# A change to a kernel

A Trainium2 kernel in raw Bass. Each change is traced through the code before it is run; then its result is given, and at the end why.

## The inputs

From the reference program:

~~~python
kernel_name = 'mk_lm_tower_d1_tok_ids2048_r4_2ecb7e'
~~~

The reference program's inputs, by name, type and shape:

~~~text
x: int32 [16, 128]
L0_tok_W: float32 [32000, 512]
L0_tok_delta_values: float32 [32768]
L0_tok_token_indices: int32 [64]
L0_attn_w_q: float32 [512, 512]
L0_attn_w_k: float32 [128, 512]
L0_attn_w_v: float32 [128, 512]
L0_attn_w_o: float32 [512, 512]
L0_ffn_gate_weight: float32 [64, 512]
L0_ffn_w_gate: float32 [64, 512, 192]
L0_ffn_w_up: float32 [64, 512, 192]
L0_ffn_w_down: float32 [64, 192, 512]
~~~

## The kernel

This version passes the check below. Parts that the changes do not touch are left out, as marked.

~~~python
from contextlib import ExitStack
import concourse.bass as bass
from concourse import mybir
P = 128
F32 = mybir.dt.float32
BF16 = mybir.dt.bfloat16
I32 = mybir.dt.int32
U32 = mybir.dt.uint32
ALU = mybir.AluOpType
ACT = mybir.ActivationFunctionType
X = mybir.AxisListType.X
EPS = 1e-5
MASK = float(2.0 ** 100)
FAR = float(2 ** 22)
SLOTS = 4
class Chain:
    def __init__(self, eng, sem):
        self.eng, self.sem, self.count = eng, sem, 0
    def mark(self, ins):
        ins.then_inc(self.sem, 1)
        self.count += 1
    def wait(self):
        self.eng.wait_ge(self.sem, self.count)
    def restart(self):
        self.wait()
        self.eng.sem_clear(self.sem)
        self.count = 0
def hold(eng, sem, value, held):
    eng.wait_ge(sem, value)
    eng.sem_inc(held, 1)
def dedup_moe_lm_tower(nc, x, tok_w, tok_delta, tok_idx, w_q, w_k, w_v, w_o, gate_w, w_gate, w_up, w_down, out):
    B, S = x.shape
    VOCAB, D = tok_w.shape
    NTRAIN = tok_idx.shape[0]
    KVD = w_k.shape[0]
    E, _, I = w_gate.shape
    TOPK = 8
    DH = 16
    H = D // DH
    G = KVD // DH
    R = H // G
    C = D // P
    IC, IP = 2, I // 2
    ROWS = B * S
    NCH = ROWS // P + 1
    HALVES = G // 4
    PAIRS = (ROWS * TOPK // P + E) // 2
    TILES = 2 * PAIRS + 8
    assert S == P and C == 4 and R == 4 and G == 8 and H * DH == D
    xn_dram = nc.dram_tensor("xn_rows", (ROWS + P, D), F32).ap()
    y_dram = nc.dram_tensor("y_rows", (ROWS + P, D), F32).ap()
    list_dram = nc.dram_tensor("expert_lists", (NCH * P * E, 2), I32).ap()
    list_rows = list_dram.rearrange("(c r e) t -> r c (e t)", r=P, e=E)
    with ExitStack() as ctx:
        def sb(name, shape, dt=F32):
            return ctx.enter_context(nc.sbuf_tensor(name, shape, dt))
        def sem(name):
            return ctx.enter_context(nc.semaphore(name))
        bank = [ctx.enter_context(nc.psum_tensor(f"bank{i}", [P, 512], F32)) for i in range(8)]
        ident = sb("ident", [P, P])
        earlier = sb("earlier", [P, P])
        earlier_b = sb("earlier_b", [P, P], BF16)
# ... lines 63 to 80 left out
        delta = sb("delta", [NTRAIN, D])
        ids_row_i = sb("ids_row_i", [P, ROWS], I32)
        ids_col_i = sb("ids_col_i", [P, B], I32)
        train_i = sb("train_i", [P, NTRAIN], I32)
# ... lines 85 to 111 left out
        valid_now = sb("valid_now", [P, 1])
        valid = sb("valid", [P, 1])
        trained = sb("trained", [P, P])
        trainedT = sb("trainedT", [NTRAIN, P])
        w_row = sb("w_row", [P, D])
        h = sb("h", [P, D])
        h_next = scratch[:, 0:D]
        xn1 = scratch[:, D:2 * D]
        xn1T = scratch[:, 2 * D:3 * D].rearrange("p (c t) -> p c t", c=C)
        stats = sb("stats", [P, 6])
        mv = sb("mv", [P, 2])
        minus_half = sb("minus_half", [P, 1])
        var_eps = sb("var_eps", [P, 1])
        rstd = sb("rstd", [P, 1])
        xn = sb("xn", [P, D])
        xnT = sb("xnT", [P, C, P])
        q_pad = sb("q_pad", [P, HALVES, R, 4, 32])
        k_pad = sb("k_pad", [P, HALVES, 4, 32])
        v_aug = sb("v_aug", [P, G, DH + 1])
        qT = sb("qT", [P, HALVES, R, P])
        kT = sb("kT", [P, HALVES, P])
        negmax = sb("negmax", [P, G, R])
        probs = sb("probs", [P, 2, R, P])
        probsT = sb("probsT", [P, 2, R, P])
        rden = sb("rden", [P, H])
        attn = sb("attn", [P, H, DH])
        h2 = sb("h2", [P, D])
        lmax = sb("lmax", [P, 1])
        lexp = sb("lexp", [P, E])
        lsum = sb("lsum", [P, 1])
        lrec = sb("lrec", [P, 1])
        score = sb("score", [P, E])
        top = sb("top", [P, TOPK])
        top_i = sb("top_i", [P, TOPK], U32)
        top_f = sb("top_f", [P, TOPK])
        topsum = sb("topsum", [P, 1])
        toprec = sb("toprec", [P, 1])
        is_e = sb("is_e", [P, TOPK, E])
        picked = sb("picked", [P, TOPK, E])
        mask = sb("mask", [P, E])
        mask_b = sb("mask_b", [P, E], BF16)
        rank = sb("rank", [P, E])
        taken = sb("taken", [P, E])
        rank_k = sb("rank_k", [P, TOPK])
# ... lines 156 to 200 left out
        reps_ready = sem("reps_ready")
        held = sem("held")
        dve_steps = sem("dve_steps")
        act_steps = sem("act_steps")
        pool_steps = sem("pool_steps")
        pick_ready = sem("pick_ready")
        rec_psum = sem("rec_psum")
        id_ready = sem("id_ready")
        row_gathered = sem("row_gathered")
        trained_ready = sem("trained_ready")
        trainedT_psum = sem("trainedT_psum")
        trainedT_ready = sem("trainedT_ready")
        delta_psum = sem("delta_psum")
        var_ready = sem("var_ready")
        rstd_ready = sem("rstd_ready")
        xn1_ready = sem("xn1_ready")
        xn1T_psum = sem("xn1T_psum")
        xn1T_ready = sem("xn1T_ready")
        q_psum = sem("q_psum")
        kv_psum = sem("kv_psum")
        q_ready = sem("q_ready")
        kv_ready = sem("kv_ready")
        h_ready = sem("h_ready")
        qkT_psum = sem("qkT_psum")
        qkT_ready = sem("qkT_ready")
        scores_psum = sem("scores_psum")
        max_ready = sem("max_ready")
        probs_ready = sem("probs_ready")
        probsT_psum = sem("probsT_psum")
        probsT_even = sem("probsT_even")
        probsT_odd = sem("probsT_odd")
        attn_psum = sem("attn_psum")
        attn_ready = sem("attn_ready")
        attnT_psum = sem("attnT_psum")
        attnT_ready = sem("attnT_ready")
        proj_psum = sem("proj_psum")
        xn2_ready = sem("xn2_ready")
        xn2T_psum = sem("xn2T_psum")
        xn2T_ready = sem("xn2T_ready")
        logits_psum = sem("logits_psum")
        lmax_ready = sem("lmax_ready")
        lexp_ready = sem("lexp_ready")
        mask_ready = sem("mask_ready")
        rank_psum = sem("rank_psum")
        list_ready = sem("list_ready")
# ... lines 246 to 277 left out
        PREP = 12
        block = ctx.enter_context(nc.Block())
        @block.sync
        def _(sp):
            sp.sem_inc(rows_stored, 16)
            sp.sem_inc(h2_stored, 16)
            sp.dma_start(ids_col_i[:, :], x.rearrange("b s -> s b"), allow_slow_non_contiguous=True).then_inc(ids_in, 16)
            sp.dma_start(ids_row_i[:, :], x.rearrange("(o b) s -> o (b s)", o=1).broadcast_to([P, ROWS])).then_inc(ids_in, 16)
            sp.dma_start(train_i[:, :], tok_idx.rearrange("(o n) -> o n", o=1).broadcast_to([P, NTRAIN])).then_inc(ids_in, 16)
            sp.dma_start(delta_nat[:, :, :], tok_delta.rearrange("(c p n) -> p c n", c=C, p=P)).then_inc(weights_in, 16)
# ... lines 288 to 298 left out
            def load_expert(e, s):
                sp.dma_start(wgu[:, s, 0, :], gate_v[e]).then_inc(slot_in[s], 16)
                sp.dma_start(wgu[:, s, 1, :], up_v[e]).then_inc(slot_in[s], 16)
                sp.dma_start(wdn[:, s, :], down_v[e]).then_inc(slot_in[s], 16)
            for s in range(SLOTS):
                load_expert(s, s)
            sp.wait_ge(ntiles_ready, 1)
            ntiles = sp.value_load(ntiles_i[0:1, 0:1], min_val=1, max_val=B)
            sp.wait_ge(pads_written, 48)
            with sp.Fori(0, ntiles) as n:
                sp.wait_ge(h2_ready, n + 1)
                sp.dma_start(y_dram[bass.ts(n, P), :], h2[:, :]).then_inc(h2_stored, 16)
                sp.wait_ge(xn2_ready, n + 1)
                sp.dma_start(xn_dram[bass.ts(n, P), :], xn[:, :]).then_inc(rows_stored, 16)
            def landed(turn, s):
                sp.wait_ge(slot_in[s], turn * 48)
                sp.sem_inc(expert_in, 1)
# ... lines 316 to 332 left out
        def _(pool):
# ... lines 334 to 336 left out
            iota = nc.gpsimd.iota
            kw = dict(allow_small_or_imprecise_dtypes=True)
            steps.mark(nc.gpsimd.memset(ones[:, :], 1.0))
            steps.mark(nc.gpsimd.memset(ones_b[:, :], 1.0))
# ... lines 341 to 354 left out
            steps.mark(iota(pad_list[:, :, 0], [[0, E]], base=ROWS, channel_multiplier=1))
            steps.mark(nc.gpsimd.affine_select(out=ident[:, :], in_=ones[:, :], compare_op=ALU.is_equal, fill=0.0,
                                               base=0, pattern=[[-1, P]], channel_multiplier=1))
            steps.mark(nc.gpsimd.affine_select(out=earlier[:, :], in_=ones[:, :], compare_op=ALU.is_gt, fill=0.0,
# ... lines 359 to 367 left out
            pool.wait_ge(ntiles_ready, 1)
            ntiles = pool.value_load(ntiles_i[0:1, 0:1], min_val=1, max_val=B)
            def gather_rows(t):
                hold(pool, id_ready, t + 1, held)
                nc.gpsimd.indirect_dma_start(w_row[:, :], None, tok_w, bass.IndirectOffsetOnAxis(ap=id_i[:, 0:1], axis=0),
                                             bounds_check=VOCAB - 1, oob_is_err=False).then_inc(row_gathered, 16)
            def inverse_root(k):
                pool.wait_ge(var_ready, k)
                nc.gpsimd.tensor_tensor(rstd[:, :], var_eps[:, :], minus_half[:, :], ALU.pow).then_inc(rstd_ready, 1)
            def scatter_lists(ks):
                for k in ks:
                    nc.gpsimd.indirect_dma_start(list_flat, bass.IndirectOffsetOnAxis(ap=dest[:, k:k + 1], axis=0),
                                                 list_rec[:, k, :], None, bounds_check=NCH * P * E - 1,
                                                 oob_is_err=False).then_inc(lists_scattered, 16)
            def lists_done(k):
                pool.wait_ge(lists_scattered, k * (16 * TOPK) + 16 * TOPK)
                pool.sem_inc(lists_free, 1)
            gather_rows(0)
            inverse_root(1)
            pool.wait_ge(pads_written, 48)
            with pool.Fori(0, ntiles) as n:
                gather_rows(n + 1)
                inverse_root(n * 2 + 2)
                hold(pool, list_ready, n + 1, held)
                scatter_lists(range(TOPK))
                lists_done(n)
                inverse_root(n * 2 + 3)
            hold(pool, list_ready, ntiles + 1, held)
            scatter_lists(range(TOPK))
            lists_done(ntiles)
            pool.dma_start(lists[:, :, :].rearrange("p (c e) t -> p c (e t)", c=NCH), list_rows).then_inc(in_turn, 16)
            pool.wait_ge(table_ready, 1)
            pairs = pool.value_load(tab_pairs[0:1, 0:1], min_val=1, max_val=PAIRS)
            hold(pool, rows_stored, ntiles * 16 + 16, held)
            hold(pool, h2_stored, ntiles * 16 + 16, held)
            pool.wait_ge(in_turn, 16)
            def column(g):
                return pool.value_load(tab_col[0:1, bass.ds(g, 1)], min_val=0, max_val=NCH * E - 1)
            def gather(g, u):
                c = column(g)
                steps.mark(nc.gpsimd.tensor_copy(gidx[u][:, :], lists[:, bass.ds(c, 1), 0]))
                steps.wait()
                nc.gpsimd.indirect_dma_start(xg[u].rearrange("p a c -> p (a c)"), None, xn_dram,
                                             bass.IndirectOffsetOnAxis(ap=gidx[u][:, 0:1], axis=0),
                                             bounds_check=ROWS + P - 1, oob_is_err=False).then_inc(xg_in[u], 16)
            def scatter(g, u):
                c = column(g)
                steps.mark(nc.gpsimd.tensor_copy(sidx[u][:, :], lists[:, bass.ds(c, 1), 0]))
                steps.wait()
                nc.gpsimd.indirect_dma_start(y_dram, bass.IndirectOffsetOnAxis(ap=sidx[u][:, 0:1], axis=0), y[u],
                                             None, bounds_check=ROWS + P - 1, oob_is_err=True,
                                             compute_op=ALU.add).then_inc(in_turn, 16)
            gather(0, 0)
# ... lines 421 to 425 left out
            with pool.Fori(0, pairs) as m:
                for u in range(2):
                    g = m * 2 + u
                    pool.wait_ge(xgT_psum, g + 2)
                    hold(pool, xg_in[1 - u], m * 16 + 16 + 16 * u, held)
                    gather(g + 3, 1 - u)
                    pool.wait_ge(y_ready, g + 3)
# ... lines 433 to 435 left out
                steps.restart()
            hold(pool, in_turn, pairs * 32 + 16, held)
            for u in range(2):
                hold(pool, xg_in[u], pairs * 16 + 32 - 16 * u, held)
            pool.wait_ge(reps_ready, 1)
            for b in range(B):
# ... lines 442 to 447 left out
        def _(act):
# ... lines 449 to 454 left out
            for i, o in enumerate(outs):
                act.wait_ge(prep_psum, i + 1)
                nc.scalar.copy(o, bank[i % 4][0:o.shape[0], 0:o.shape[1]]).then_inc(prep_out, 1)
            act.wait_ge(ntiles_ready, 1)
            ntiles = act.value_load(ntiles_i[0:1, 0:1], min_val=1, max_val=B)
            def embed_delta(t):
                act.wait_ge(trainedT_psum, t + 1)
                nc.scalar.copy(trainedT[:, :], bank[3][0:NTRAIN, 128:256]).then_inc(trainedT_ready, 1)
            def embed_transposed(t):
                act.wait_ge(xn1T_psum, t + 1)
                nc.scalar.copy(xn1T.rearrange("p c t -> p (c t)"), bank[3][:, :]).then_inc(xn1T_ready, 1)
            def queries(t):
                act.wait_ge(q_psum, t + 1)
                for f in range(HALVES):
                    last = nc.scalar.mul(q_pad[:, f, :, :, 0:DH], bank[2][:, f * 256:f * 256 + 256]
                                         .rearrange("p (i r d) -> p r i d", r=R, d=DH), DH ** -0.5)
                last.then_inc(q_ready, 1)
            def keys_values(t):
                act.wait_ge(kv_psum, t + 1)
                nc.scalar.mul(v_aug[:, :, 0:DH], bank[0][:, KVD:2 * KVD].rearrange("p (g d) -> p g d", d=DH), rec[:, 2:3])
                nc.scalar.mul(v_aug[:, :, DH], ones[:, 0:G], rec[:, 2:3])
                for f in range(HALVES):
                    last = nc.scalar.copy(k_pad[:, f, :, 0:DH], bank[0][:, f * 64:f * 64 + 64]
                                          .rearrange("p (i d) -> p i d", d=DH))
                last.then_inc(kv_ready, 1)
            def transposed_queries(t):
                act.wait_ge(qkT_psum, t + 1)
                nc.scalar.copy(kT[:, :, :].rearrange("p f t -> p (f t)"), bank[2][:, 0:2 * P])
                nc.scalar.copy(qT[:, 0, :, :].rearrange("p r t -> p (r t)"), bank[0][:, :]).then_inc(qkT_ready, 1)
                nc.scalar.copy(h[:, :], h_next).then_inc(h_ready, 1)
            def transposed_probs(n, g):
                act.wait_ge(probsT_psum, n * G + g + 1)
                nc.scalar.copy(probsT[:, 1, :, :].rearrange("p r t -> p (r t)"), bank[5][:, :]).then_inc(probsT_odd, 1)
            embed_delta(0)
            embed_transposed(0)
            queries(0)
            keys_values(0)
            transposed_queries(0)
            with act.Fori(0, ntiles) as n:
                for g in range(G):
                    act.wait_ge(max_ready, n * G + g + 1)
                    if g >= 2:
                        act.wait_ge(probsT_psum, n * G + g - 1)
                    for r in range(R):
                        last = nc.scalar.activation(probs[:, g % 2, r, :], bank[g % 3][:, r * P:(r + 1) * P], ACT.Exp,
                                                    bias=negmax[:, g, r:r + 1])
                    last.then_inc(probs_ready, 1)
                    if g == 0:
                        embed_delta(n + 1)
                    if g % 2 == 0 and g >= 2:
                        transposed_probs(n, g - 1)
                transposed_probs(n, G - 1)
                embed_transposed(n + 1)
                act.wait_ge(attnT_psum, n + 1)
                nc.scalar.copy(xnT[:, :, :].rearrange("p c t -> p (c t)"), bank[4][:, :]).then_inc(attnT_ready, 1)
                queries(n + 1)
                keys_values(n + 1)
                act.wait_ge(xn2T_psum, n + 1)
                nc.scalar.copy(xnT[:, :, :].rearrange("p c t -> p (c t)"), bank[4][:, :]).then_inc(xn2T_ready, 1)
                transposed_queries(n + 1)
                act.wait_ge(lmax_ready, n + 1)
                nc.scalar.activation(lexp[:, :], bank[5][:, 0:E], ACT.Exp, bias=lmax[:, 0:1],
                                     accum_out=lsum[:, 0:1]).then_inc(lexp_ready, 1)
            act.wait_ge(table_ready, 1)
            pairs = act.value_load(tab_pairs[0:1, 0:1], min_val=1, max_val=PAIRS)
            def transposed_rows(g, u):
                act.wait_ge(xgT_psum, g + 1)
                nc.scalar.copy(xgT[u].rearrange("p c t -> p (c t)"), bank[u][:, :]).then_inc(xgT_ready, 1)
            def silu_gate(g, u, after=True):
                if after:
                    act.wait_ge(hid_ready, g)
                act.wait_ge(gu_psum, g + 1)
                nc.scalar.activation(silu[:, :], bank[2 + u][:, 0:I], ACT.Silu).then_inc(silu_ready, 1)
# ... lines 528 to 536 left out
        def _(dve):
            steps = Chain(dve, dve_steps)
            dve.sem_inc(y_ready, 2)
            step, wait = steps.mark, steps.wait
            ts, tt, stt, red = (nc.vector.tensor_scalar, nc.vector.tensor_tensor, nc.vector.scalar_tensor_tensor,
                                nc.vector.tensor_reduce)
            dve.wait_ge(ids_in, 48)
            for raw, ids in ((ids_row_i, scratch), (ids_col_i, ids_col), (train_i, train)):
                step(ts(ids[:, :], raw[:, :], 0.0, float(VOCAB), ALU.is_lt, ALU.mult))
                wait()
                step(tt(ids[:, :], ids[:, :], raw[:, :], ALU.add))
                wait()
                if ids is not train:
                    step(ts(ids[:, :], ids[:, :], float(VOCAB - 1), 0.0, ALU.min, ALU.max))
                    wait()
            dve.wait_ge(consts, 1)
            same_v = same[:, :].rearrange("p (b j) -> p b j", b=B)
            ids_v = scratch[:, :].rearrange("p (b j) -> p b j", b=B)
            step(tt(same_v, ids_v, ids_col[:, :].unsqueeze(2).broadcast_to([P, B, S]), ALU.is_equal))
            wait()
            step(red(times[:, :], same_v, X, ALU.add))
            step(tt(ids_v, same_v, later[:, :].unsqueeze(1).broadcast_to([P, B, S]), ALU.mult))
            wait()
            step(nc.vector.tensor_copy(attrs[:, :, 2], times[:, :]))
            step(red(seen[:, :], ids_v, X, ALU.add))
            wait()
            ts(first[:, :], seen[:, :], 0.0, None, ALU.is_equal).then_inc(first_ready, 1)
            step(nc.vector.tensor_copy(ids_col_i[:, :], ids_col[:, :]))
            wait()
            step(ts(low[:, :], ids_col_i[:, :], 255, None, ALU.bitwise_and))
            step(ts(high[:, :], ids_col_i[:, :], 8, None, ALU.logical_shift_right))
            wait()
            step(nc.vector.tensor_copy(attrs[:, :, 0], high[:, :]))
            step(nc.vector.tensor_copy(attrs[:, :, 1], low[:, :]))
            step(ts(attrs[:, :, 3], col[:, 0:B], 1.0, None, ALU.add))
            dve.wait_ge(ranks_psum, 1)
            step(nc.vector.tensor_copy(rank_in_seq[:, :], bank[7][:, 0:B]))
            step(nc.vector.tensor_copy(distinct[:, :], bank[7][:, 64:64 + B]))
            step(nc.vector.memset(fill[:, 0:1], 0.0))
            wait()
            for b in range(B):
                step(ts(keep[:, b:b + 1], distinct[:, b:b + 1], fill[:, b:b + 1], float(P), ALU.add, ALU.is_le))
                wait()
                step(stt(out=fill[:, b + 1:b + 2], in0=fill[:, b:b + 1], scalar=keep[:, b:b + 1],
                         in1=distinct[:, b:b + 1], op0=ALU.mult, op1=ALU.add))
                wait()
            step(ts(keep[:, :], keep[:, :], -1.0, 1.0, ALU.mult, ALU.add))
            wait()
            step(nc.vector.tensor_tensor_scan(skips[:, :], keep[:, :], zeros[:, 0:B], 0.0, ALU.add, ALU.add))
            wait()
            ins = ts(ntiles_i[0:1, 0:1], skips[0:1, B - 1:B], 1.0, None, ALU.add)
            ins.then_inc(ntiles_ready, 1)
            step(stt(out=offset[:, :], in0=skips[:, :], scalar=float(P), in1=fill[:, 1:B + 1], op0=ALU.mult, op1=ALU.add))
            wait()
            step(tt(offset[:, :], offset[:, :], distinct[:, :], ALU.subtract))
            wait()
# ... lines 593 to 598 left out
            dve.wait_ge(ntiles_ready, 1)
            ntiles = dve.value_load(ntiles_i[0:1, 0:1], min_val=1, max_val=B)
            dve.wait_ge(prep_out, PREP)
            steps.restart()
            def pick_tokens(t):
                tt(pick[:, :, :], first_slot[:, :].unsqueeze(2).broadcast_to([P, B, P]),
                   col[:, 0:P].unsqueeze(1).broadcast_to([P, B, P]), ALU.is_equal).then_inc(pick_ready, 1)
                dve.wait_ge(pick_ready, t + 1)
                step(ts(first_slot[:, :], first_slot[:, :], -float(P), None, ALU.add))
            def embed_ids(t):
                dve.wait_ge(rec_psum, t + 1)
                step(nc.vector.tensor_copy(rec[:, :], bank[3][:, 0:4]))
                wait()
                step(stt(out=id_f[:, :], in0=rec[:, 0:1], scalar=256.0, in1=rec[:, 1:2], op0=ALU.mult, op1=ALU.add))
                wait()
                nc.vector.tensor_copy(id_i[:, :], id_f[:, :]).then_inc(id_ready, 1)
                ts(trained[:, 0:NTRAIN], train[:, :], id_f[:, 0:1], None, ALU.is_equal).then_inc(trained_ready, 1)
            def embed_sequences():
                step(ts(seq_is[:, :], col[:, 1:B + 1], rec[:, 3:4], None, ALU.is_equal))
                step(nc.vector.tensor_copy(valid_now[:, :], valid_next[:, :]))
                wait()
                step(ts(k_pad[:, :, :, DH:32].rearrange("p f i d -> p (f i) d"),
                        seq_is[:, :].unsqueeze(1).broadcast_to([P, G, B]), -1.0, None, ALU.add))
                step(ts(q_pad[:, :, :, :, DH:32].rearrange("p f r i d -> p (f r i) d"),
                        seq_is[:, :].unsqueeze(1).broadcast_to([P, H, B]), MASK, None, ALU.mult))
                step(ts(valid_next[:, :], rec[:, 2:3], 0.0, None, ALU.is_gt))
            def moments(src):
                step(nc.vector.bn_stats(stats[:, :], src))
                wait()
                step(nc.vector.bn_aggr(mv[:, :], stats[:, :]))
                wait()
                ts(var_eps[:, :], mv[:, 1:2], EPS, None, ALU.add).then_inc(var_ready, 1)
            def normalise(dst, src, k, ready):
                dve.wait_ge(rstd_ready, k)
                ts(dst, src, mv[:, 0:1], rstd[:, 0:1], ALU.subtract, ALU.mult).then_inc(ready, 1)
            def embed_rows(t):
                dve.wait_ge(row_gathered, t * 16 + 16)
                dve.wait_ge(delta_psum, t + 1)
                step(tt(h_next, w_row[:, :], bank[3][:, :], ALU.add))
                wait()
                moments(h_next)
            def transposed_queries(t):
                dve.wait_ge(qkT_psum, t + 1)
                nc.vector.tensor_copy(qT[:, 1, :, :].rearrange("p r t -> p (r t)"), bank[1][:, :]).then_inc(qkT_ready, 1)
            def route_mask(k):
                dve.wait_ge(lexp_ready, k + 1)
                step(nc.vector.reciprocal(lrec[:, :], lsum[:, :]))
                wait()
                step(ts(score[:, :], lexp[:, :], lrec[:, 0:1], None, ALU.mult))
                wait()
                step(nc.vector.max(top[:, :], score[:, :]))
                wait()
                step(nc.vector.max_index(top_i[:, :], top[:, :], score[:, :]))
                step(red(topsum[:, :], top[:, :], X, ALU.add))
                wait()
                step(nc.vector.reciprocal(toprec[:, :], topsum[:, :]))
                step(nc.vector.tensor_copy(top_f[:, :], top_i[:, :]))
                wait()
                step(tt(is_e[:, :, :], col[:, 0:E].unsqueeze(1).broadcast_to([P, TOPK, E]),
                        top_f[:, :].unsqueeze(2).broadcast_to([P, TOPK, E]), ALU.is_equal))
                wait()
                step(red(mask[:, :], is_e[:, :, :].rearrange("p k e -> p e k"), X, ALU.add))
                wait()
                ts(mask_b[:, :], mask[:, :], valid[:, 0:1], None, ALU.mult).then_inc(mask_ready, 1)
            def route_lists(k):
# ... lines 664 to 667 left out
                step(tt(picked[:, :, :], is_e[:, :, :], rank[:, :].unsqueeze(1).broadcast_to([P, TOPK, E]), ALU.mult))
                step(ts(far[:, :], valid[:, :], -FAR, FAR, ALU.mult, ALU.add))
                wait()
                step(red(rank_k[:, :], picked[:, :, :], X, ALU.add))
                wait()
                step(stt(out=dest_f[:, :], in0=rank_k[:, :], scalar=float(E), in1=top_f[:, :], op0=ALU.mult, op1=ALU.add))
                wait()
                dve.wait_ge(lists_free, k + 1)
                step(ts(dest[:, :], dest_f[:, :], far[:, 0:1], None, ALU.add))
                step(nc.vector.tensor_copy(list_rec[:, :, 0], my_slot[:, :].broadcast_to([P, TOPK])))
                step(ts(list_rec[:, :, 1].bitcast(F32), top[:, :], toprec[:, 0:1], None, ALU.mult))
                step(nc.vector.tensor_copy(valid[:, :], valid_now[:, :]))
                wait()
                ts(my_slot[:, :], my_slot[:, :], float(P), None, ALU.add).then_inc(list_ready, 1)
            pick_tokens(0)
            embed_ids(0)
            embed_sequences()
            pick_tokens(1)
            embed_rows(0)
            normalise(xn1, h_next, 1, xn1_ready)
            transposed_queries(0)
            dve.wait_ge(kv_ready, 1)
            embed_ids(1)
            steps.restart()
            with dve.Fori(0, ntiles) as n:
                def row_max(g):
                    dve.wait_ge(scores_psum, n * G + g + 1)
                    step(red(negmax[:, g, :], bank[g % 3][:, :].rearrange("p (r k) -> p r k", r=R), X, ALU.max))
                    wait()
                    ts(negmax[:, g, :], negmax[:, g, :], -1.0, None, ALU.mult).then_inc(max_ready, 1)
                for g in range(3):
                    row_max(g)
                embed_sequences()
                for g in range(G):
                    if g % 2 == 0:
                        dve.wait_ge(probsT_psum, n * G + g + 1)
                        nc.vector.tensor_copy(probsT[:, 0, :, :].rearrange("p r t -> p (r t)"),
                                              bank[4][:, :]).then_inc(probsT_even, 1)
                    if g + 3 < G:
                        row_max(g + 3)
                    if g == 0:
                        route_mask(n)
                    if g == 3:
                        route_lists(n)
                    if g == 4:
                        dve.wait_ge(h_ready, n + 1)
                        embed_rows(n + 1)
                    if g == 5:
                        normalise(xn1, h_next, n * 2 + 2, xn1_ready)
                dve.wait_ge(attn_psum, n + 1)
                for f in range(HALVES):
                    o = bank[6 + f][:, 0:16 * 17].rearrange("p (h d) -> p h d", d=17)
                    step(nc.vector.reciprocal(rden[:, f * 16:f * 16 + 16], o[:, :, DH]))
                wait()
                for f in range(HALVES):
                    o = bank[6 + f][:, 0:16 * 17].rearrange("p (h d) -> p h d", d=17)
                    last = tt(attn[:, f * 16:f * 16 + 16, :], o[:, :, 0:DH],
                              rden[:, f * 16:f * 16 + 16].unsqueeze(2).broadcast_to([P, 16, DH]), ALU.mult)
                last.then_inc(attn_ready, 1)
                pick_tokens(n + 2)
                dve.wait_ge(proj_psum, n + 1)
                dve.wait_ge(h2_stored, n * 16 + 16)
                tt(h2[:, :], h[:, :], bank[5][:, :], ALU.add).then_inc(h2_ready, 1)
                dve.wait_ge(h2_ready, n + 1)
                moments(h2[:, :])
                dve.wait_ge(rows_stored, n * 16 + 16)
                normalise(xn[:, :], h2[:, :], n * 2 + 3, xn2_ready)
                transposed_queries(n + 1)
                dve.wait_ge(kv_ready, n + 2)
                embed_ids(n + 2)
                dve.wait_ge(logits_psum, n + 1)
                step(red(lmax[:, :], bank[5][:, 0:E], X, ALU.max))
                wait()
                ts(lmax[:, :], lmax[:, :], -1.0, None, ALU.mult).then_inc(lmax_ready, 1)
                steps.restart()
            route_mask(ntiles)
            route_lists(ntiles)
            wait()
            dve.wait_ge(counts_psum, 1)
            step(nc.vector.tensor_copy(count_e[:, :], bank[0][0:E, 0:1]))
            wait()
            step(ts(more[:, :], tile_starts[0:E, :], count_e[:, 0:1], None, ALU.is_lt))
            wait()
            step(red(tiles_e[:, :], more[:, :], X, ALU.add))
            wait()
            ts(tiles_eb[:, :], tiles_e[:, :], 1.0, None, ALU.max).then_inc(tiles_ready, 1)
            dve.wait_ge(upto_psum, 1)
            step(nc.vector.tensor_copy(upto_e[:, :], bank[1][0:E, 0:1]))
# ... lines 756 to 784 left out
            def gate(g, u):
                c = dve.value_load(tab_col[0:1, bass.ds(g, 1)], min_val=0, max_val=NCH * E - 1)
                dve.wait_ge(silu_ready, g + 1)
                stt(out=hid[u][:, :, :].rearrange("p a c -> p (a c)"), in0=bank[2 + u][:, I:2 * I],
                    scalar=lists[:, bass.ds(c, 1), 1].bitcast(F32), in1=silu[:, :], op0=ALU.mult,
                    op1=ALU.mult).then_inc(hid_ready, 1)
# ... lines 791 to 804 left out
        def _(pe):
            mm, tr = nc.tensor.matmul, nc.tensor.transpose
            pe.wait_ge(consts, 1)
            groups = [[(delta_nat[:, c, :], NTRAIN, c * P) for c in range(C)]]
# ... lines 809 to 814 left out
            for i, pieces in enumerate(groups):
                if i >= 4:
                    pe.wait_ge(prep_out, i - 3)
                for src, rows, at in pieces:
                    k = src.shape[0]
                    last = tr(bank[i % 4][0:rows, at:at + k], src, ident[0:k, 0:k])
                last.then_inc(prep_psum, 1)
            pe.wait_ge(first_ready, 1)
            mm(bank[7][:, 0:B], earlier[:, :], first[:, :], start=True, stop=True)
            mm(bank[7][:, 64:64 + B], ones[:, :], first[:, :], start=True, stop=True).then_inc(ranks_psum, 1)
            pe.wait_ge(ntiles_ready, 1)
            ntiles = pe.value_load(ntiles_i[0:1, 0:1], min_val=1, max_val=B)
            pe.wait_ge(prep_out, PREP)
            def embed_records(t):
                pe.wait_ge(pick_ready, t + 1)
                for b in range(B):
                    last = mm(bank[3][:, 0:4], pick[:, b, :], attrs[:, b, :], start=(b == 0), stop=(b == B - 1))
                last.then_inc(rec_psum, 1)
            def embed_trained(t):
                pe.wait_ge(trained_ready, t + 1)
                tr(bank[3][:, 128:256], trained[:, :], ident[:, :]).then_inc(trainedT_psum, 1)
            def embed_delta(t):
                pe.wait_ge(trainedT_ready, t + 1)
                mm(bank[3][:, :], trainedT[:, :], delta[:, :], start=True, stop=True).then_inc(delta_psum, 1)
            def transpose_rows(src, dst):
                for c in range(C):
                    last = tr(dst[:, c * P:(c + 1) * P], src[:, c * P:(c + 1) * P], ident[:, :])
                return last
            def embed_transposed(t):
                pe.wait_ge(xn1_ready, t + 1)
                transpose_rows(xn1, bank[3]).then_inc(xn1T_psum, 1)
            def queries(t, chunks):
                if chunks[0] == 0:
                    pe.wait_ge(xn1T_ready, t + 1)
                for c in chunks:
                    last = mm(bank[2][:, :], xn1T[:, c, :], wqT[:, c, :], start=(c == 0), stop=(c == C - 1))
                if c == C - 1:
                    last.then_inc(q_psum, 1)
            def keys_values(t):
                for c in range(C):
                    last = mm(bank[0][:, 0:2 * KVD], xn1T[:, c, :], wkvT[:, c, :], start=(c == 0), stop=(c == C - 1))
                last.then_inc(kv_psum, 1)
            def transpose_queries(t):
                pe.wait_ge(q_ready, t + 1)
                pe.wait_ge(kv_ready, t + 1)
                for f in range(HALVES):
                    for r in range(R):
                        tr(bank[f][:, r * P:(r + 1) * P], q_pad[:, f, r, :, :].rearrange("p i d -> p (i d)"), ident[:, :])
                    last = tr(bank[2][:, f * P:(f + 1) * P], k_pad[:, f, :, :].rearrange("p i d -> p (i d)"), ident[:, :])
                last.then_inc(qkT_psum, 1)
            def list_ranks(k):
                pe.wait_ge(mask_ready, k + 1)
                mm(bank[7][:, 0:E], earlier_b[:, :], mask_b[:, :], start=True, stop=True)
                mm(bank[7][:, E:2 * E], ones_b[:, :], mask_b[:, :], start=True, stop=True).then_inc(rank_psum, 1)
            embed_records(0)
            embed_trained(0)
            embed_delta(0)
            embed_transposed(0)
            queries(0, range(C))
            keys_values(0)
            transpose_queries(0)
            embed_records(1)
            with pe.Fori(0, ntiles) as n:
                pe.wait_ge(qkT_ready, n * 2 + 2)
                def scores(g):
                    f, at = g // 4, g % 4 * 32
                    for r in range(R):
                        last = mm(bank[g % 3][:, r * P:(r + 1) * P], qT[at:at + 32, f, r, :], kT[at:at + 32, f, :],
                                  start=True, stop=True)
                    last.then_inc(scores_psum, 1)
                def transpose_probs(g):
                    pe.wait_ge(probs_ready, n * G + g + 1)
                    for r in range(R):
                        last = tr(bank[4 + g % 2][:, r * P:(r + 1) * P], probs[:, g % 2, r, :], ident[:, :])
                    last.then_inc(probsT_psum, 1)
                for g in range(3):
                    scores(g)
                embed_trained(n + 1)
                transpose_probs(0)
                for g in range(G):
                    if g + 3 < G:
                        scores(g + 3)
                    if g == 0:
                        embed_delta(n + 1)
                    if g + 1 < G:
                        transpose_probs(g + 1)
                    if g == 2:
                        list_ranks(n)
                    pe.wait_ge(probsT_odd if g % 2 else probsT_even, n * (G // 2) + g // 2 + 1)
                    for r in range(R):
                        hd = g % 4 * R + r
                        last = mm(bank[6 + g // 4][:, hd * 17:hd * 17 + 17], probsT[:, g % 2, r, :], v_aug[:, g, :],
                                  start=True, stop=True)
                    if g == 6:
                        embed_transposed(n + 1)
                last.then_inc(attn_psum, 1)
                queries(n + 1, (0, 1))
                pe.wait_ge(attn_ready, n + 1)
                transpose_rows(attn[:, :, :].rearrange("p h d -> p (h d)"), bank[4]).then_inc(attnT_psum, 1)
                queries(n + 1, (2,))
                pe.wait_ge(attnT_ready, n + 1)
                for c in range(C):
                    last = mm(bank[5][:, :], xnT[:, c, :], woT[:, c, :], start=(c == 0), stop=(c == C - 1))
                last.then_inc(proj_psum, 1)
                queries(n + 1, (3,))
                keys_values(n + 1)
                pe.wait_ge(xn2_ready, n + 1)
                transpose_rows(xn, bank[4]).then_inc(xn2T_psum, 1)
                transpose_queries(n + 1)
                embed_records(n + 2)
                pe.wait_ge(xn2T_ready, n + 1)
                for c in range(C):
                    last = mm(bank[5][:, 0:E], xnT[:, c, :], gwT[:, c, :], start=(c == 0), stop=(c == C - 1))
                last.then_inc(logits_psum, 1)
            list_ranks(ntiles)
            hold(pe, list_ready, ntiles + 1, held)
            hold(pe, qkT_ready, ntiles * 2 + 2, held)
            tr(bank[0][0:E, 0:P], taken[:, :], ident[:, :]).then_inc(counts_psum, 1)
            pe.wait_ge(tiles_ready, 1)
            mm(bank[1][0:E, 0:1], upto[0:E, 0:E], tiles_eb[:, :], start=True, stop=True).then_inc(upto_psum, 1)
            pe.wait_ge(past_ready, 1)
            mm(bank[2][0:1, 0:TILES], ones_b[0:E, 0:1], past[:, :], start=True, stop=True)
            mm(bank[3][0:1, 0:TILES], tiles_eb[:, :], past[:, :], start=True, stop=True)
            mm(bank[4][0:1, 0:1], ones_b[0:E, 0:1], tiles_eb[:, :], start=True, stop=True)
            mm(bank[5][0:1, 0:E], tiles_eb[:, :], upto[0:E, 0:E], start=True, stop=True).then_inc(table_psum, 1)
            pe.wait_ge(chosen_ready, 1)
            for b in range(B):
                last = mm(bank[6][:, b:b + 1], same[:, b * S:(b + 1) * S], chosen[:, b:b + 1], start=True, stop=True)
            last.then_inc(reps_psum, 1)
            pe.wait_ge(table_ready, 1)
            pairs = pe.value_load(tab_pairs[0:1, 0:1], min_val=1, max_val=PAIRS)
            def transpose_gathered(g, u, turn):
                pe.wait_ge(xg_in[u], turn * 16)
                for c in range(C):
                    last = tr(bank[u][:, c * P:(c + 1) * P], xg[u][:, :, c], ident[:, :])
                last.then_inc(xgT_psum, 1)
            def gate_up(g, u):
                slot = pe.value_load(tab_slot[0:1, bass.ds(g, 1)], min_val=0, max_val=SLOTS - 1)
                need = pe.value_load(tab_exp[0:1, bass.ds(g, 1)], min_val=1, max_val=E)
                pe.wait_ge(expert_in, need)
                pe.wait_ge(xgT_ready, g + 1)
                for c in range(C):
                    last = mm(bank[2 + u][:, 0:2 * I], xgT[u][:, c, :],
                              wgu[:, bass.ds(slot, 1), :, c * I:(c + 1) * I].rearrange("p o w i -> p (o w) i"),
                              start=(c == 0), stop=(c == C - 1))
                last.then_inc(gu_psum, 1)
# ... lines 961 to 963 left out
            with pe.Fori(0, pairs) as m:
                for u in range(2):
                    g = m * 2 + u
                    pe.wait_ge(hid_ready, g + 1)
                    for c in range(IC):
                        last = tr(bank[4 + u][0:IP, c * P:(c + 1) * P], hid[u][:, :, c], ident[:, :])
                    last.then_inc(hidT_psum, 1)
                    gate_up(g + 1, 1 - u)
# ... lines 972 to 975 left out
                    for c in range(IC):
                        last = mm(bank[6 + u][:, :], hidT[u][:, c, :],
                                  wdn[:, bass.ds(slot, 1), c * D:(c + 1) * D].rearrange("p o n -> p (o n)"),
                                  start=(c == 0), stop=(c == IC - 1))
                    last.then_inc(y_psum, 1)
_INS = ['x', 'L0_tok_W', 'L0_tok_delta_values', 'L0_tok_token_indices', 'L0_attn_w_q', 'L0_attn_w_k', 'L0_attn_w_v',
        'L0_attn_w_o', 'L0_ffn_gate_weight', 'L0_ffn_w_gate', 'L0_ffn_w_up', 'L0_ffn_w_down']
_OUTS = [((16, 128, 512), 'float32')]
build = dedup_moe_lm_tower
def kernel(**inputs):
# ... lines 986 to 991 left out
    for name in _INS:
        a = _np.ascontiguousarray(inputs[name])
        arrays[f"in_{name}_dram"] = a
        args.append(nc.dram_tensor(f"in_{name}_dram", a.shape, _mybir.dt.from_np(a.dtype), kind="ExternalInput").ap())
    for i, (shape, dtype) in enumerate(_OUTS):
        dt = _mybir.dt.from_np(_np.dtype(dtype))
        args.append(nc.dram_tensor(f"out_{i}_dram", shape, dt, kind="ExternalOutput").ap())
# ... lines 999 to 1002 left out
~~~

## The check

Each version is built for the chip and then run in the instruction-level simulator with its race detector on. The run must end, and the outputs must be finite and agree with the reference within bounds. A version can fail by a data race, a semaphore race, a deadlock, NaN or inf, wrong values, a read of memory that it has not written, or a refusal by the build. The simulator fills memory that was never written with NaN and refuses most reads of bytes that still belong to an earlier tile.

## Change 1, to the kernel above

~~~diff
--- before.py
+++ after.py
@@ -129,10 +129,10 @@
         k_pad = sb("k_pad", [P, HALVES, 4, 32])
         v_aug = sb("v_aug", [P, G, DH + 1])
         qT = sb("qT", [P, HALVES, R, P])
-        kT = sb("kT", [P, HALVES, P])
-        negmax = sb("negmax", [P, G, R])
-        probs = sb("probs", [P, 2, R, P])
-        probsT = sb("probsT", [P, 2, R, P])
+        kT = ids_row_i[:, 0:HALVES * 4 * P].bitcast(F32).rearrange("p (f i t) -> p f i t", f=HALVES, i=4)
+        negmax = sb("negmax", [P, G, 4])
+        probs = sb("probs", [P, 2, 4, P])
+        probsT = sb("probsT", [P, 2, 4, P])
         rden = sb("rden", [P, H])
         attn = sb("attn", [P, H, DH])
         h2 = sb("h2", [P, D])
@@ -222,7 +222,8 @@
         kv_ready = sem("kv_ready")
         h_ready = sem("h_ready")
         qkT_psum = sem("qkT_psum")
-        qkT_ready = sem("qkT_ready")
+        qT_ready = sem("qT_ready")
+        kT_ready = sem("kT_ready")
         scores_psum = sem("scores_psum")
         max_ready = sem("max_ready")
         probs_ready = sem("probs_ready")
@@ -479,8 +480,8 @@
                 last.then_inc(kv_ready, 1)
             def transposed_queries(t):
                 act.wait_ge(qkT_psum, t + 1)
-                nc.scalar.copy(kT[:, :, :].rearrange("p f t -> p (f t)"), bank[2][:, 0:2 * P])
-                nc.scalar.copy(qT[:, 0, :, :].rearrange("p r t -> p (r t)"), bank[0][:, :]).then_inc(qkT_ready, 1)
+                for f in range(HALVES):
+                    nc.scalar.copy(qT[:, f, :, :].rearrange("p r t -> p (r t)"), bank[f][:, :]).then_inc(qT_ready, 1)
                 nc.scalar.copy(h[:, :], h_next).then_inc(h_ready, 1)
             def transposed_probs(n, g):
                 act.wait_ge(probsT_psum, n * G + g + 1)
@@ -495,9 +496,9 @@
                     act.wait_ge(max_ready, n * G + g + 1)
                     if g >= 2:
                         act.wait_ge(probsT_psum, n * G + g - 1)
-                    for r in range(R):
-                        last = nc.scalar.activation(probs[:, g % 2, r, :], bank[g % 3][:, r * P:(r + 1) * P], ACT.Exp,
-                                                    bias=negmax[:, g, r:r + 1])
+                    for i in range(4):
+                        last = nc.scalar.activation(probs[:, g % 2, i, :], bank[g % 3][:, i * P:(i + 1) * P], ACT.Exp,
+                                                    bias=negmax[:, g, i:i + 1])
                     last.then_inc(probs_ready, 1)
                     if g == 0:
                         embed_delta(n + 1)
@@ -569,6 +570,7 @@
             step(nc.vector.tensor_copy(attrs[:, :, 0], high[:, :]))
             step(nc.vector.tensor_copy(attrs[:, :, 1], low[:, :]))
             step(ts(attrs[:, :, 3], col[:, 0:B], 1.0, None, ALU.add))
+            step(nc.vector.memset(kT, 0.0))
             dve.wait_ge(ranks_psum, 1)
             step(nc.vector.tensor_copy(rank_in_seq[:, :], bank[7][:, 0:B]))
             step(nc.vector.tensor_copy(distinct[:, :], bank[7][:, 64:64 + B]))
@@ -637,9 +639,13 @@
                 step(tt(h_next, w_row[:, :], bank[3][:, :], ALU.add))
                 wait()
                 moments(h_next)
-            def transposed_queries(t):
+            def transposed_keys(t):
                 dve.wait_ge(qkT_psum, t + 1)
-                nc.vector.tensor_copy(qT[:, 1, :, :].rearrange("p r t -> p (r t)"), bank[1][:, :]).then_inc(qkT_ready, 1)
+                for f in range(HALVES):
+                    for i in range(4):
+                        last = nc.vector.tensor_copy(kT[i * 32:i * 32 + 32, f, i, :],
+                                                     bank[2][i * 32:i * 32 + 32, f * P:(f + 1) * P])
+                    last.then_inc(kT_ready, 1)
             def route_mask(k):
                 dve.wait_ge(lexp_ready, k + 1)
                 step(nc.vector.reciprocal(lrec[:, :], lsum[:, :]))
@@ -685,7 +691,7 @@
             pick_tokens(1)
             embed_rows(0)
             normalise(xn1, h_next, 1, xn1_ready)
-            transposed_queries(0)
+            transposed_keys(0)
             dve.wait_ge(kv_ready, 1)
             embed_ids(1)
             steps.restart()
@@ -732,7 +738,7 @@
                 moments(h2[:, :])
                 dve.wait_ge(rows_stored, n * 16 + 16)
                 normalise(xn[:, :], h2[:, :], n * 2 + 3, xn2_ready)
-                transposed_queries(n + 1)
+                transposed_keys(n + 1)
                 dve.wait_ge(kv_ready, n + 2)
                 embed_ids(n + 2)
                 dve.wait_ge(logits_psum, n + 1)
@@ -875,17 +881,16 @@
             transpose_queries(0)
             embed_records(1)
             with pe.Fori(0, ntiles) as n:
-                pe.wait_ge(qkT_ready, n * 2 + 2)
                 def scores(g):
-                    f, at = g // 4, g % 4 * 32
-                    for r in range(R):
-                        last = mm(bank[g % 3][:, r * P:(r + 1) * P], qT[at:at + 32, f, r, :], kT[at:at + 32, f, :],
-                                  start=True, stop=True)
-                    last.then_inc(scores_psum, 1)
+                    f, r = g // R, g % R
+                    pe.wait_ge(qT_ready, n * 2 + f + 1)
+                    pe.wait_ge(kT_ready, n * 2 + f + 1)
+                    mm(bank[g % 3][:, :], qT[:, f, r, :], kT[:, f, :, :].rearrange("p i t -> p (i t)"),
+                       start=True, stop=True).then_inc(scores_psum, 1)
                 def transpose_probs(g):
                     pe.wait_ge(probs_ready, n * G + g + 1)
-                    for r in range(R):
-                        last = tr(bank[4 + g % 2][:, r * P:(r + 1) * P], probs[:, g % 2, r, :], ident[:, :])
+                    for i in range(4):
+                        last = tr(bank[4 + g % 2][:, i * P:(i + 1) * P], probs[:, g % 2, i, :], ident[:, :])
                     last.then_inc(probsT_psum, 1)
                 for g in range(3):
                     scores(g)
@@ -901,9 +906,10 @@
                     if g == 2:
                         list_ranks(n)
                     pe.wait_ge(probsT_odd if g % 2 else probsT_even, n * (G // 2) + g // 2 + 1)
-                    for r in range(R):
-                        hd = g % 4 * R + r
-                        last = mm(bank[6 + g // 4][:, hd * 17:hd * 17 + 17], probsT[:, g % 2, r, :], v_aug[:, g, :],
+                    f, r = g // R, g % R
+                    for i in range(4):
+                        hd = i * R + r
+                        last = mm(bank[6 + f][:, hd * 17:hd * 17 + 17], probsT[:, g % 2, i, :], v_aug[:, f * 4 + i, :],
                                   start=True, stop=True)
                     if g == 6:
                         embed_transposed(n + 1)
@@ -928,7 +934,7 @@
                 last.then_inc(logits_psum, 1)
             list_ranks(ntiles)
             hold(pe, list_ready, ntiles + 1, held)
-            hold(pe, qkT_ready, ntiles * 2 + 2, held)
+            hold(pe, qT_ready, ntiles * 2 + 2, held)
             tr(bank[0][0:E, 0:P], taken[:, :], ident[:, :]).then_inc(counts_psum, 1)
             pe.wait_ge(tiles_ready, 1)
             mm(bank[1][0:E, 0:1], upto[0:E, 0:E], tiles_eb[:, :], start=True, stop=True).then_inc(upto_psum, 1)
~~~

### Trace

1. Hunks in diff order.
 - Buffers: `kT` becomes an fp32 view of `ids_row_i` columns 0..1023, shape [128, 2, 4, 128]. `negmax`, `probs` and `probsT` keep their sizes, since R = 4.
 - Semaphores: `qkT_ready` is replaced by `qT_ready` and `kT_ready`.
 - ACT `transposed_queries`: copies `bank[0]` and `bank[1]` to `qT[:, 0]` and `qT[:, 1]`, with one increment each. The copy from `bank[2]` is gone.
 - ACT exp loop: index r renamed i.
 - DVE prologue: adds `memset(kT, 0.0)`.
 - DVE `transposed_keys`: eight copies from `bank[2]` quadrants into diagonal blocks of `kT`, with an increment of `kT_ready` after each four. Two call sites are renamed.
 - PE: the loop-head wait `qkT_ready, n * 2 + 2` is removed. `scores(g)` becomes one 512-column matmul with two waits on `n * 2 + f + 1`. `transpose_probs` is renamed in its index.
 - PE attention matmuls: new `hd` and `v_aug` indices.
 - PE tail: hold on `qT_ready`.

2. Alias size. `ids_row_i` is [128, ROWS] int32 with ROWS = 16 * 128 = 2048, and the view needs 2*4*128 = 1024 words. It fits, and element sizes match. Does anyone still need the ids? The printed reader is the DVE loop over `raw`, and its `tt(ids, ids, raw)` is followed by `wait()`. The loading DMA is covered by `dve.wait_ge(ids_in, 48)`. The memset comes later on the same engine. Some declarations and helper lines are left out, so another alias cannot be excluded, but the printed lines show none.

3. Are the off-diagonal blocks written before PE reads them? `step(nc.vector.memset(kT, 0.0))` is followed, three steps later, by `wait()`, then by much more DVE work before `transposed_keys(0)` increments `kT_ready`. PE reads `kT` only after that increment. Each later round rewrites only the diagonal blocks, so the zeros persist.

4. Arithmetic of the new scores. `q_pad[:, f, r]` flattens (i d), so partition i*32+d of `qT[:, f, r, :]` is group i, dimension d. `kT[i*32:i*32+32, f, i, :]` is nonzero only in its own quadrant. Contraction over 128 partitions therefore gives, in columns i*128..i*128+127, the scores of group f*4+i with query r. The result has 512 fp32 columns, exactly one bank. Operand partitions match, 0..127 in both.

5. Attention indices. For g = 0: f = 0, r = 0, hd = 0, 4, 8, 12, with v groups 0..3. For g = 5: f = 1, r = 1, hd = 1, 5, 9, 13, with v groups 4..7. For g = 7: hd = 3, 7, 11, 15. Head order is group*R + r, so each head is written once per round. All matmuls of a half land in `bank[6 + f]`, disjoint columns, each with its own start and no later accumulation. Nothing is lost by clearing bits.

6. Legality of the DVE copies: start partitions 0, 32, 64 and 96 in both operands, one PSUM input, fp32. Only the fourth copy of each half increments. The Trainium skill describes VectorE as a strict FIFO, and the three earlier copies sit ahead of the fourth in it. This closes for the diagonal blocks themselves.

7. Counts. Per round t, ACT adds 2 to `qT_ready` and DVE adds 2 to `kT_ready`. Entering n = 0 each will reach 2; entering n = 1, 4. `scores(0..3)` have f = 0 and wait for 2n+1. `scores(4..7)` wait for 2n+2. No value is unreachable, so no deadlock arises. The tail hold `ntiles * 2 + 2` matches ntiles + 1 rounds.

8. What did the removed wait protect? `pe.wait_ge(qkT_ready, n * 2 + 2)` held PE until both evacuations were finished, covering banks 0, 1 and 2. Does the replacement still cover them? At n = 0 `transpose_queries(0)` fills `bank[0]` (q half 0), `bank[1]` (q half 1) and `bank[2]` (k). ACT then reads `bank[0]` and makes `qT_ready` 1, then reads `bank[1]` and makes it 2.
 - `scores(0)` writes `bank[0]`, waiting for `qT_ready >= 1`. That bank has been read, so this closes.
 - `scores(1)` writes `bank[1][:, :]`, with f = 1 // 4 = 0, so it waits for `qT_ready >= 1` and `kT_ready >= 1`. The ACT read of `bank[1]` is the one that makes `qT_ready` 2. Nothing here waits for it.

9. Does some other PE wait order that read? Between `transpose_queries(0)` and `scores(1)` PE executes `embed_records(1)`, whose wait is `pick_ready >= 2`, from DVE `pick_tokens(1)`, issued before DVE's `transposed_keys(0)`. `kT_ready >= 1` comes from DVE, whose `transposed_keys` waits only for `qkT_psum`, not for ACT. For a middle round, n = 5, PE has passed `xn2T_ready >= 5`, which ACT increments before `transposed_queries(5)`. None follows the copy of `bank[1]`. The read and the overwrite are unordered in every round.

10. Bank 2 likewise. DVE half 0 reads `bank[2][:, 0:128]` and gives `kT_ready` 1. Half 1 reads `bank[2][:, 128:256]` and gives 2. `scores(2)` has f = 0, waits for 2n+1, and overwrites all 512 columns of `bank[2]`. The half-1 copies may still be reading. The first wait for 2n+2 is `scores(4)`, too late.

11. Could timing hide it? DVE's four small copies are slower than one ACT copy by the fixed cost per instruction, so the ACT read of `bank[1]` may often be over before `scores(1)` writes. That is a duration, not an ordering: no semaphore carries it. Had the read been late, half-1 queries would be destroyed and the same bank and quadrants accessed by two engines, which the Trainium skill calls a PSUM collision.

12. Remaining places. `kT` overwrite for round n+1: DVE waits for `qkT_psum >= n + 2`, which PE increments after all scores of round n, so it closes. `scores(3)` onto `bank[0]` follows `transpose_probs(0)`, which waited for `probs_ready`, so the exp read is done. The tail's `bank[2]` matmul waits for `past_ready`; its producer is left out, but `tiles_ready` before it is incremented by DVE after its last `transposed_keys`, so that closes. `list_ranks` in `route_lists` is untouched.

13. Weighing. Layout, values, zero fill and counts hold. The weakened wait leaves two unordered read/overwrite pairs, first `bank[1]` (ACT read against `scores(1)`), then `bank[2]` (DVE read against `scores(2)`), already at n = 0. A detector that follows semaphores should report a data race there. The remaining doubt is that actual timing may keep them apart.

Verdict before the run: it fails with a data race (chance of passing: 10 in 100).

### Result

The version failed with a data race.

~~~text
PsumBankConflict: PSUM bank conflict (core 0): PE WRITE(bank1) and the earlier Activation READ(bank1) both use PSUM bank 1, partitions 0-31, and nothing orders them: the earlier instruction is Activation instruction #22 and engine PE is only synchronized with Activation instructions through #21.
Prior Instruction I-768 : ACT TensorCopy out=[dt.float32@qT_set+512:[[1024, 128], [1, 512]]] in=[dt.float32@bank1_set:[[512, 128], [1, 512]]]  update:S[qT_ready]++1
Current Instruction I-1617 :  PE Matmult wait:S[kT_ready]>=R[PE_tmp_1610] out=[dt.float32@bank1_set:[[512, 128], [1, 512]]] in=[dt.float32@ids_row_i_set:[[2048, 128], [1, 512]], dt.float32@qT_set+128:[[1024, 128], [1, 128]]] start_tensor_calc=True stop_tensor_calc=True tile_size=(128, 128) tile_position=(0, 0)  update:S[scores_psum]++1
~~~

## Trying a fix

Steps 8 and 9 name it: Activation instruction #22 is the bank1 copy whose increment makes `qT_ready` 2, but `scores(1)` synchronizes only through #21, the bank0 copy. Step 10 finds the same slip for `kT_ready` and bank 2. Each wait must follow the bank overwritten too.

~~~diff
--- before.py
+++ after.py
@@ -884,6 +884,6 @@
                 def scores(g):
                     f, r = g // R, g % R
-                    pe.wait_ge(qT_ready, n * 2 + f + 1)
-                    pe.wait_ge(kT_ready, n * 2 + f + 1)
+                    pe.wait_ge(qT_ready, n * 2 + min(g, 1) + 1)
+                    pe.wait_ge(kT_ready, n * 2 + min(g // 2, 1) + 1)
                     mm(bank[g % 3][:, :], qT[:, f, r, :], kT[:, f, :, :].rearrange("p i t -> p (i t)"),
                        start=True, stop=True).then_inc(scores_psum, 1)
~~~

`scores(1)` now waits for both query copies and `scores(2)` for both key halves, before overwriting banks 1 and 2. `scores(0)` still needs only the first halves. Later calls wait for 2n+2, which each producer reaches without needing any score of that round, so no deadlock arises. The remaining risk is a second fault hidden by the first, likely a left-out use of `ids_row_i`; the printed lines show none, so passing is likely. Chance of passing: 88 in 100.

The patched version passed the check.

The run confirms that the two raised waits order the reads of both banks; the patched version was not run on a chip. The patch cures the fault without more order than those reads need. It gives up part of the overlap the change allowed: `scores(1)` no longer starts before the second query copy ends, nor `scores(2)` before the second key half. `scores(0)` still needs first halves only. The kept `kT` layout passed with it; neither raised wait was tested alone.

## Why change 1 failed

The deciding rule comes from the message and a skill page: accesses by two engines to one PSUM bank and quadrant must be ordered. Before the change, `pe.wait_ge(qkT_ready, n * 2 + 2)` gave that order for banks 0 to 2. By the Trainium skill's account of PSUM collisions, a chip does not arbitrate: an overlap raises an error and mostly gives the reader wrong data. No run shows how often the two accesses would meet on a chip.

The trace in hindsight. The forecast was right. Step 8 decided it, and step 9 excluded other orderings. Step 12 says "`list_ranks` in `route_lists` is untouched": `list_ranks` is a separate PE function, called from the PE block, not part of DVE's `route_lists`. Step 11 is a guess about duration. It sets four DVE copies against "one ACT copy", yet the read of `bank[1]` is ACT's second copy. The result settles that no hidden order covers that read. Steps 2 and 12 touch left-out lines (other aliases, the `past_ready` producer); the verdict does not rest on them. The second pair, in step 10, is not named by the message. The patched version orders it too, so no run showed it alone.

To carry over. When one full wait is split into per-half waits, check each PSUM bank the consumer overwrites as well as the operand it reads: the reader that frees that bank may signal only with the later half.
